# A change to a kernel

A Trainium2 kernel in raw Bass. Each change is traced through the code before it is run; then its result is given, and at the end why.

## The inputs

The reference program's inputs, by name, type and shape:

~~~text
L0_attn_x: float32 [16, 256, 128]
L0_attn_Wq: float32 [4096, 128]
L0_attn_bq: float32 [4096]
L0_attn_Wk: float32 [512, 128]
L0_attn_bk: float32 [512]
L0_attn_Wv: float32 [512, 128]
L0_attn_bv: float32 [512]
L0_attn_Wo: float32 [128, 4096]
L0_attn_bo: float32 [128]
L0_attn_sinks: float32 [64]
L0_ffn_gate_kernel: float32 [128, 16]
L0_ffn_gate_bias: float32 [16]
L0_ffn_w_gate: float32 [16, 128, 64]
L0_ffn_w_up: float32 [16, 128, 64]
L0_ffn_w_down: float32 [16, 64, 128]
L0_ffn_sw_gate: float32 [128, 128]
L0_ffn_sw_up: float32 [128, 128]
L0_ffn_sw_down: float32 [128, 128]
L0_c: float32 [16, 128]
L0_wmod: float32 [128, 768]
L1_attn_wq_lat: float32 [128, 32]
L1_attn_wk_lat: float32 [128, 32]
L1_attn_wv_lat: float32 [128, 32]
L1_attn_wq_heads: float32 [32, 128]
L1_attn_wk_heads: float32 [32, 128]
L1_attn_wv_heads: float32 [32, 128]
L1_attn_w_proj: float32 [128, 128]
L1_attn_b_proj: float32 [128]
L1_ffn_phi_w: float32 [2048, 128]
L1_ffn_phi_b: float32 [2048]
L1_ffn_expert_w: float32 [64, 128, 128]
L1_ffn_expert_b: float32 [64, 128]
L1_c: float32 [16, 128]
L1_wmod: float32 [128, 768]
L2_attn_miu_x: float32 [1, 1, 128]
L2_attn_lambda_: float32 [5, 1, 1, 128]
L2_attn_A_lora: float32 [128, 160]
L2_attn_B_lora: float32 [5, 32, 128]
L2_attn_td_miu: float32 [1, 1, 128]
L2_attn_td_A: float32 [128, 64]
L2_attn_td_B: float32 [64, 128]
L2_attn_u: float32 [2, 64]
L2_attn_Wr: float32 [128, 128]
L2_attn_Wk: float32 [128, 128]
L2_attn_Wv: float32 [128, 128]
L2_attn_Wg: float32 [128, 128]
L2_attn_Wo: float32 [128, 128]
L2_attn_gn_gamma: float32 [128]
L2_attn_gn_beta: float32 [128]
L2_ffn_Wg: float32 [16, 128]
L2_ffn_W1: float32 [16, 128, 128]
L2_ffn_b1: float32 [16, 128]
L2_ffn_W2: float32 [16, 128, 128]
L2_ffn_b2: float32 [16, 128]
L2_ffn_W3: float32 [16, 128, 128]
L2_ffn_b3: float32 [16, 128]
L2_c: float32 [16, 128]
L2_wmod: float32 [128, 768]
L3_attn_Wq: float32 [128, 128]
L3_attn_bq: float32 [128]
L3_attn_Wk: float32 [128, 128]
L3_attn_bk: float32 [128]
L3_attn_Wv: float32 [128, 128]
L3_attn_bv: float32 [128]
L3_attn_Wo: float32 [128, 128]
L3_attn_bo: float32 [128]
L3_ffn_Wg: float32 [8, 128]
L3_ffn_W1: float32 [8, 256, 128]
L3_ffn_W2: float32 [8, 128, 256]
L3_ffn_W3: float32 [8, 256, 128]
L3_c: float32 [16, 128]
L3_wmod: float32 [128, 768]
~~~

## The kernel

This version passes the check below. Parts that the changes do not touch are left out, as marked.

~~~python
from contextlib import ExitStack
import numpy as np
import concourse.bass as bass
from concourse import mybir
F32 = mybir.dt.float32
I32 = mybir.dt.int32
U32 = mybir.dt.uint32
BF16 = mybir.dt.bfloat16
F32R = mybir.dt.float32r
ALU = mybir.AluOpType
ACT = mybir.ActivationFunctionType
AX = mybir.AxisListType.X
P = 128
NB = 16
NT = 32
# ... lines 16 to 41 left out
        self.sem, self.n = sem, 0
    def then(self, inst):
        inst.then_inc(self.sem, 1)
        self.n += 1
        return self.n
    def hold(self, e):
        if self.n:
            e.wait_ge(self.sem, self.n)
class Sig:
    def __init__(self, sem, base):
        self.sem, self.base = sem, base
    def __call__(self, v):
        return self.sem, self.base + v
def past(e, sig, v):
    if v > 0:
        e.wait_ge(sig.sem, sig.base + v)
def done(inst, sig, when=True):
    if when:
        inst.then_inc(sig.sem, 1)
class Region:
    def __init__(self, ap, width_):
        self.ap, self.w, self.at = ap, width_, 0
    def get(self, n):
        a = self.at
        self.at += n
        assert self.at <= self.w, (self.at, self.w)
        return self.ap[:, a:a + n]
    def many(self, n, w):
        return [self.get(w) for _ in range(n)]
# ... lines 71 to 78 left out
def sems(k, kind, **totals):
    out = {}
    for n, total in totals.items():
        key = f"{kind}_{n}"
        if key not in k.counted:
            k.counted[key] = [k.ctx.enter_context(k.nc.semaphore(key)), 0]
        sem, base = k.counted[key]
# ... lines 86 to 91 stand in the diff
    k.counted = {}
    sem = lambda n: ctx.enter_context(nc.semaphore(n))
    one = lambda n: Sig(sem(n), 0)
    k.cd, k.cp, k.ca, k.cq = (Chain(sem(f"s_{n}")) for n in ("dve", "pe", "act", "pool"))
    k.dsem = {n: sem(f"d_{n}") for n in list(PACKS) + ["x", "out"]}
    k.d_row, k.d_add = sem("d_row"), sem("d_add")
    k.d_in = [sem(f"d_in{i}") for i in range(3)]
    k.hrow = nc.dram_tensor("hrow_dram", (NB * 256, 256), F32, kind="Internal").ap()
    k.crow = nc.dram_tensor("crow_dram", (16, NB * 256), F32, kind="Internal").ap()
    sb = lambda n, w: ctx.enter_context(nc.sbuf_tensor(n, [P, w], F32))
    k.X = sb("X", 4096)
    k.HT = sb("HT", 4096)
# ... lines 104 to 106 left out
    k.C_tile = sb("C", width(CONST))
    k.C = views(k.C_tile, CONST)
# ... lines 109 to 117 left out
    k.s_row, k.s_rows = (one(f"s_gate_{n}") for n in ("row", "rows"))
    k.s_mexp, k.s_msT, k.s_mmm, k.s_mod = (one(f"s_mod_{n}") for n in ("exp", "sT", "mm", "mod"))
    k.n_stats = 0
    k.bank = [ctx.enter_context(nc.psum_tensor(f"ps{i}", [P, 512], F32)) for i in range(8)]
    return k
def load(k, e, name, tile):
    w = width(PACKS[name])
    e.dma_start(tile[:, 0:w], k.dram[name][:, :]).then_inc(k.dsem[name], 16)
def transpose(k, e, out, in_):
    return e.transpose(out, in_, k.C["ident"])
# ... lines 128 to 146 left out
def modulation_act(k, m, e):
    e.wait_ge(k.dsem["mods"], 16)
    for l in range(4):
        done(e.activation(m.e1[:, 16 * l:16 * l + 16], m.M[f"c{l}"], ACT.Exp, bias=0.0, scale=-1.0), k.s_mexp, l == 3)
def modulation_pe(k, m, e):
    e.wait_ge(k.dsem["const"], 16)
# ... lines 153 to 167 left out
def modulation_last_dve(k, m, e):
    c = k.cd
    e.wait_ge(k.dsem["const"], 16)
# ... lines 171 to 176 left out
    c.then(e.tensor_scalar(a, g, 0.0, 2.0, ALU.is_ge, ALU.mult))
    c.hold(e)
    c.then(e.tensor_scalar(a, a, -1.0, None, ALU.add))
    c.then(e.scalar_tensor_tensor(out=b, in0=g, scalar=-1.0, in1=g, op0=ALU.mult, op1=ALU.max))
    c.hold(e)
    c.then(e.tensor_scalar(b, b, 0.25, None, ALU.max))
    c.hold(e)
    e.tensor_tensor(g, a, b, ALU.mult).then_inc(k.s_mod.sem, 1)
def gate_rows_plan(k, l, no):
    g = K()
# ... lines 187 to 196 stand in the diff
def gate_rows_act(k, g, e, banks):
    for h in range(4):
        e.wait_ge(*k.s_row(4 * g.no + h + 1))
        e.activation(k.gbbc[:, 512 * h:512 * h + 512], banks[h % 2][:, :], ACT.Copy).then_inc(k.s_rows.sem, 1)
def layernorm_plan(k, l, sub, no, region, th=None):
    n = K()
    n.no, n.s_c, n.th = no, 96 * l + 48 * sub, th
# ... lines 204 to 210 left out
def layernorm_dve(k, n, e, between=None):
# ... lines 212 to 216 left out
    for i in range(NT):
        if i > 7:
            e.wait_ge(*k.s_turned(32 * n.no + i - 7))
        e.tensor_scalar(n.xn[i % 8], k.X[:, i * 128:(i + 1) * 128], n.mean[:, i:i + 1], n.rstd[:, i:i + 1],
                        ALU.subtract, ALU.mult).then_inc(k.s_xn.sem, 1)
        if i == 7 and between is not None:
            between()
def layernorm_pe(k, n, e, logits=None):
# ... lines 225 to 236 left out
    e.activation(n.v1, n.v1, ACT.Sqrt, bias=0.0, scale=1.0).then_inc(k.s_std.sem, 1)
# ... lines 238 to 263 left out
def group_rows_dve(k, n, e, B, js):
    for j in js:
        i = 4 * B + j
        past(e, k.s_turned, (32 * n.no + i - 7) if i > 7 else 0)
        e.tensor_scalar(n.xn[i % 8], k.X[:, i * 128:(i + 1) * 128], n.mean[:, i:i + 1], n.rstd[:, i:i + 1],
                        ALU.subtract, ALU.mult).then_inc(k.s_xn.sem, 1)
# ... lines 270 to 279 left out
def attention_plan(k, l, no, w, t_w):
    a = K()
    a.l, a.w, a.t_w, a.no = l, w, t_w, no
    a.nG, a.HG, a.d, a.CH = 8, 8, 64, 4
    a.scale = a.d ** -0.5
# ... lines 285 to 306 left out
    a.s = sems(k, "a", zero=2, part=4, keys=a.groups // 2, early=u, half=3 * u, merged=2 * u, masked=3 * u, shift=u, sshift=u, exps=u, sexp=u, inv=u, norm=2 * u, turn=2 * u,
# ... lines 308 to 318 left out
def attention_pe(k, a, e):
    s, w = a.s, a.w
    h0 = 16 * a.no
    taken = lambda step, n: a.uses[step, n] + 1
# ... lines 323 to 377 left out
    def values(i):
# ... lines 379 to 416 left out
def attention_dve(k, a, e):
    s, w, c_ = a.s, a.w, k.cd
# ... lines 419 to 421 left out
    e.scalar_tensor_tensor(out=a.isold, in0=k.C["ident"], scalar=-NEG, in1=k.C["mwin"][:, 0:128], op0=ALU.mult,
                           op1=ALU.add).then_inc(s["part"].sem, 1)
    e.tensor_tensor(a.isnew, k.C["ident"], k.C["tri"], ALU.add).then_inc(s["part"].sem, 1)
    for r in range(2):
        rows = slice(64 * r, 64 * r + 64)
# ... lines 427 to 445 left out
                            a.side[:, 256:512].rearrange("p (t w) -> p t w", t=2), bv, ALU.add).then_inc(s["free"].sem, 1)
# ... lines 447 to 449 left out
    old = k.C["mwin"][:, 0:128].unsqueeze(1).broadcast_to([P, 2, 128])
# ... lines 451 to 454 left out
    def mask(i, bank):
        sm, mx = a.Sm[i % 2], a.mxs[i % 4]
# ... lines 457 to 465 left out
    both = lambda ap: ap.rearrange("p (t h) -> p t h", t=2)
# ... lines 467 to 475 left out
    def shift(i):
        ng, tk = a.ngs[i % 4], a.tks[i % 4]
        q0 = 8 * (i // 2 % a.nG) + 4 * (i % 2)
        over = lambda ap: ap[:, q0:q0 + 4].unsqueeze(1).broadcast_to([P, 2, 4])
# ... lines 480 to 533 left out
def attention_act(k, a, e):
# ... lines 535 to 544 left out
    def weights(i, first, last):
        for x in range(first, last):
            c = 4 + x if x < 4 else x - 4
            at, w_ = 128 * x, 128
            done(e.activation(a.Pr[i % 4][:, at:at + w_], a.Sm[i % 2][:, at:at + w_], ACT.Exp,
                              bias=a.ngs[i % 4][:, c:c + 1], scale=a.scale,
                              accum_out=a.dens[i % 4][:, c:c + 1]), s["exps"], x == 7)
    def turned(i):
# ... lines 553 to 586 left out
def attention_pool(k, a, e):
# ... lines 588 to 591 left out
        e.memset(pt[:, 0:1024], 0.0).then_inc(s["zero"].sem, 1)
    for i in range(a.units):
        e.wait_ge(*s["inv"](i + 1))
        for at, c in ((0, 4), (512, 0)):
            pr = a.Pr[i % 4][:, at:at + 512].rearrange("p (h t) -> p h t", h=4)
# ... lines 597 to 602 left out
    a.l, a.no, a.causal, a.w, a.t_w, a.norm = l, no, causal, w, t_w, norm
    a.scale = 8 ** -0.5
# ... lines 605 to 610 left out
    a.whole, a.mb, a.junk = R.many(2, 512), R.many(2, 256), [k.W2[:, 384 * i:384 * i + 384] for i in range(2)]
    a.mx, a.rin = R.many(2, 32), R.many(2, 16)
    a.pick, a.hb = R.get(256).bitcast(BF16), R.get(16).bitcast(BF16)
    a.wo, a.msel, a.rows = R.get(128), R.get(4), [R.many(2, 32) for _ in range(2)]
    a.bga = R.get(16)
    a.mT = [R.get(128).bitcast(BF16) for _ in range(2)]
# ... lines 617 to 670 left out
def heads_pe(k, a, e, steps):
    s, w = a.s, a.w
    e.wait_ge(*a.t_w)
    for step, n in steps:
# ... lines 675 to 680 left out
        elif step == "far":
            b, c = divmod(n, 4)
            q, kk, m, at = *heads_part(a, n), a.mT[b % 2], 256 * (c % 2)
# ... lines 684 to 700 left out
        elif step in ("near0", "near1"):
            b, c = divmod(n, 4)
            q, kk, h, to = *heads_part(a, n), int(step[4]), 256 * (c % 2)
# ... lines 704 to 728 left out
        elif step in ("lat", "q0", "q1", "k0", "k1", "v"):
# ... lines 730 to 755 left out
        elif step in ("nat0", "nat1"):
# ... lines 757 to 787 left out
def heads_enter_dve(k, a, e):
    s, w, c_ = a.s, a.w, k.cd
    e.wait_ge(*a.t_w)
    c_.then(e.tensor_reduce(a.msel, k.C["ident"].rearrange("p (g x t) -> p x g t", g=4, t=2)[:, 0:4, :, :],
                            mybir.AxisListType.XY, ALU.add))
# ... lines 793 to 795 left out
    turned = k.C["ident"].rearrange("p (g c d) -> p c g d", g=2, c=2)
# ... lines 797 to 803 left out
        done(e.tensor_scalar(a.pick[:, 128 * c:128 * c + 128], k.C["ones"], a.msel[:, c:c + 1], -1.0, ALU.mult, ALU.mult),
             s["ready"], c == 3)
def heads_dve(k, a, e, steps):
    s, w, c_ = a.s, a.w, k.cd
    filled = lambda step, n: s["side"](a.uses[step, n] + 1)
    e.wait_ge(*s["ready"](5))
    for step, n in steps:
# ... lines 811 to 819 left out
        elif step in ("near0", "near1"):
            b, c = divmod(n, 4)
            mx = a.mx[b % 2].rearrange("p (q g c) -> p q g c", q=2, g=4)
# ... lines 823 to 834 left out
        elif step in PARTS and not a.causal:
            j, m = int(step[1]), 4 * n + PARTS.index(step)
            past(e, s["low"], m - 1)
            o, free = heads_filled(a, e, step, n)
# ... lines 839 to 841 left out
        elif step == "mb":
            mb = a.mb[n % 2].rearrange("p (x w) -> p x w", w=32)
# ... lines 844 to 851 left out
            e.tensor_tensor(mb[:, :, 1:8:2], m3, mb[:, :, 0:8:2], ALU.subtract).then_inc(s["mb"].sem, 1)
        elif step == "pv":
# ... lines 854 to 856 left out
            o, free = heads_filled(a, e, step, n)
            e.tensor_copy(a.oT[b % 2][:, 256 * c:256 * c + 256], o[:, 0:256]).then_inc(free.sem, 1)
        elif step == "v":
# ... lines 860 to 862 left out
            o, free = heads_filled(a, e, step, n)
# ... lines 864 to 870 left out
        elif step in ("nat0", "nat1"):
# ... lines 872 to 875 left out
            o, free = heads_filled(a, e, step, n)
# ... lines 877 to 879 left out
            e.tensor_tensor(o3, n3[:, :, 0:8], a.rin[qt].unsqueeze(2).broadcast_to([P, 16, 8]),
                            ALU.mult).then_inc(free.sem, 1)
        elif step == "wo":
            o, free = heads_filled(a, e, step, n)
            e.tensor_copy(a.wo, o[:, 0:128]).then_inc(free.sem, 1)
        elif step == "x":
            x = k.X[:, n * 256:n * 256 + 256]
            o, free = heads_filled(a, e, step, n)
            e.tensor_tensor(x, x, o[:, 0:256], ALU.add).then_inc(free.sem, 1)
# ... lines 889 to 892 left out
def heads_act(k, a, e, steps):
# ... lines 894 to 896 left out
    for step, n in steps:
        if step == "ht":
            o, free = heads_filled(a, e, step, n)
            group_out_act(k, a.norm, e, n, o)
            e.wait_ge(*k.s_h(16 * a.no + 2 * n + 2))
            e.nop().then_inc(free.sem, 1)
# ... lines 903 to 909 left out
        elif step == "lat":
            if n >= 2:
                e.wait_ge(*filled("v", n - 2))
            o, free = heads_filled(a, e, step, n)
            e.activation(a.lats[n % 2][0:96, :], o[0:96, 0:256], ACT.Copy, bias=0.0, scale=1.0).then_inc(free.sem, 1)
        elif step in PARTS:
# ... lines 916 to 918 left out
            sign, mask = k.C["split"][:, at:at + 1], k.C["split"][:, at + 1:at + 2]
            past(e, s["far"], 8 * (2 * n + j - 4))
            if a.causal:
                past(e, s["low"], m - 1)
                o, free = heads_filled(a, e, step, n)
                e.activation(a.whole[m % 2], o[:, :], ACT.Copy, bias=0.0, scale=mask)
                e.activation(dst, o[:, :], ACT.Copy, bias=0.0, scale=sign).then_inc(free.sem, 1)
            else:
                e.wait_ge(*heads_taken(a, step, n))
                e.activation(dst, a.whole[m % 2], ACT.Copy, bias=0.0, scale=sign)
                e.activation(a.whole[m % 2], a.whole[m % 2], ACT.Copy, bias=0.0, scale=mask).then_inc(s["high"].sem, 1)
        elif step == "mt":
            past(e, s["far"], 16 * (n - 1))
            o, free = heads_filled(a, e, step, n)
            e.activation(a.mT[n % 2], o[:, 0:256], ACT.Copy, bias=0.0, scale=1.0).then_inc(free.sem, 1)
        elif step == "out":
# ... lines 935 to 938 left out
            o, free = heads_filled(a, e, step, n)
            e.activation(a.yT[n % 2], o[:, 0:256], ACT.Identity, bias=a.bga[:, n:n + 1],
                         scale=k.modT[:, 96 * a.l + 32 + n:96 * a.l + 33 + n]).then_inc(free.sem, 1)
        elif step == "back":
            if n >= 2:
                e.wait_ge(*filled("out", n - 2))
            o, free = heads_filled(a, e, step, n)
            e.activation(a.oc[n % 2], o[:, 0:256], ACT.Copy, bias=0.0, scale=1.0).then_inc(free.sem, 1)
def heads_enter_pool(k, a, e):
    s = a.s
    e.wait_ge(*a.begin)
    for i in range(2):
# ... lines 951 to 953 left out
        e.memset(a.mb[i], 0.0).then_inc(s["ready"].sem, 1)
def heads_pool(k, a, e, steps):
    s = a.s
    for step, n in steps:
        if step in PARTS:
# ... lines 959 to 964 left out
            e.tensor_tensor(dst, a.whole[m % 2], dst.bitcast(F32), ALU.subtract).then_inc(s["low"].sem, 1)
        elif step == "far" and a.causal:
            e.wait_ge(*s["exp"](4 * n + 4))
            p4 = a.PT[n % 2].rearrange("p (g t q) -> p g t q", g=4, q=128)[:, :, 0:4:2, :]
            e.affine_select(p4, p4, [[0, 4], [0, 2], [1, 128]], ALU.is_ge, 0.0, base=0,
                            channel_multiplier=-1).then_inc(s["kept"].sem, 1)
def v3(ap, n):
    return ap.rearrange("p (t e) -> p t e", e=n)
def bc(ap, n):
    return ap.unsqueeze(len(ap.shape)).broadcast_to(list(ap.shape) + [n])
def rank(c, q, vals, n, C, out):
    C4 = C.rearrange("p (t e j) -> p t e j", e=n, j=n)
    for e in range(n):
        if e:
            c.then(q.tensor_tensor(C4[:, :, e, 0:e], vals[:, :, 0:e], vals[:, :, e:e + 1].broadcast_to([P, NT, e]),
                                   ALU.is_ge))
        c.then(q.tensor_tensor(C4[:, :, e, e:n], vals[:, :, e:n], vals[:, :, e:e + 1].broadcast_to([P, NT, n - e]),
                               ALU.is_gt))
    c.hold(q)
    c.then(q.tensor_reduce(out, C4, AX, ALU.add))
def logits_pe(k, f, e):
    n = 8 if f.l == 3 else 16
    wg = f.w["gk"] if f.l == 0 else f.w["wg"]
# ... lines 988 to 994 stand in the diff
    return batch
def gate_groups_plan(k, f, r, big):
    f.comb = v3(r.get(NT * 16), 16)
    n0 = r.at
    f.g = big.get(512), big.get(512), r.get(128), r.get(128), r.get(512), r.get(512), r.get(32), r.get(256).bitcast(BF16)
    f.C = big.get(4096).bitcast(BF16)
    f.one, f.row, f.later = [r.get(64).bitcast(BF16) for _ in range(2)], r.get(64).bitcast(BF16), r.get(256).bitcast(BF16)
    r.at = n0
    f.ranks = k.bank[4]
def gate_groups_pool(k, f, e):
    e.wait_ge(*k.s_aggr(32 * f.no + 32))
    for one, by in zip(f.one, (1.0, -1.0)):
        e.tensor_scalar(one, k.C["ident"], by, None, ALU.mult).then_inc(f.s["ready"].sem, 1)
# ... lines 1008 to 1010 left out
def gate_groups_act(k, f, e):
    e.wait_ge(*f.s["logits"](1))
# ... lines 1013 to 1026 left out
def gate_groups_dve(k, f, q, between):
    c, l, w = k.cd, f.l, f.w
    s, m, g, gr, x_, wt, den, C = f.g
# ... lines 1030 to 1066 left out
    for j in range(15):
        x = 32 * j + 32
        q.tensor_tensor(f.C[:, 512 * j + x:512 * j + 512].rearrange("p (e t) -> p e t", t=NT),
                        m[:, x - 32:x].unsqueeze(1).broadcast_to([P, 15 - j, NT]),
                        m[:, x:512].rearrange("p (e t) -> p e t", t=NT), ALU.is_ge).then_inc(f.s["beats"].sem, 1)
        between(j + 1)
    q.wait_ge(*f.s["ranked"](1))
    c.then(q.scalar_tensor_tensor(out=wt, in0=f.ranks[:, :], scalar=4.0, in1=m, op0=ALU.is_lt, op1=ALU.mult))
# ... lines 1075 to 1085 left out
def fold_plan(k, l, no, gate, t_w, r):
    f = K()
    f.l, f.no, f.gate, f.t_w = l, no, gate, t_w
# ... lines 1089 to 1093 left out
    f.sg = r.many(2, 512)
    f.h = big.many(FOLD_LAG + 2, 512)
    f.big = big
    f.acc, f.turn, f.turned = (k.bank[4], k.bank[5]), k.bank[6], k.bank[7]
    f.w2 = f.w["w2"].rearrange("p (x r d) -> p x r d", x=8, r=2)
    f.crow = k.crow
    f.s = sems(k, "f", logits=1, gexp=1, comb=1, ready=19, beats=15, ranked=1, gated=72, lifted=72, silu=72, hidden=72,
               down=72, sum=8, scaled=64, ct=8, ctp=8, folded=1)
    f.d_co = [Sig(k.dsem[n], 16) for n in ("x", "l0f")]
    f.d_cb = [Sig(k.dsem[n], 16) for n in ("const", "mods", "l0a")]
    f.ends = (k.s_h(16 * no + 16), t_w)
    return f
def fold_rows(k, f, e):
    def put(g):
        e.wait_ge(*f.s["ct"](g + 1))
        e.dma_start(f.crow[:, 512 * g:512 * g + 512], f.cT[g % 2][0:16, :]).then_inc(f.d_co[g % 2].sem, 16)
    put(0)
    for B in range(8):
        e.wait_ge(*f.d_co[B % 2](16 * (B // 2 + 1)))
        for x in range(8):
            u = 8 * B + x
            past(e, f.s["scaled"], u - 2)
            for r in range(2):
                e.dma_start(f.cB[u % 3][64 * r:64 * r + 64, :],
                            f.crow[2 * x + r:2 * x + r + 1, 512 * B:512 * B + 512].broadcast_to([64, 512])).then_inc(
# ... lines 1119 to 1192 left out
def fold_dve(k, f, e):
    s, c_ = f.s, k.cd
# ... lines 1195 to 1208 left out
    def end(B):
        rows = lambda ap: ap.rearrange("p (b t d) -> p b t d", b=2, t=2)
# ... lines 1211 to 1235 left out
        elif B and x_e in (2, 3, 4):
            group_root_dve(k, f.norm, e, B - 1, x_e - 2)
        elif B and x_e in (5, 6):
# ... lines 1239 to 1249 left out
    f.l, f.no, f.gate, f.t_w = l, no, gate, t_w
# ... lines 1251 to 1254 left out
    f.sg, f.ym, f.acc = r.many(3, 512), r.many(2, 512), r.many(2, 512)
# ... lines 1256 to 1268 left out
def moe_pe(k, f, e):
    s, w, l, E = f.s, f.w, f.l, f.E
    for sem, v in f.ends:
        e.wait_ge(sem, v)
    for u in range(8 * E + MOE_LAG):
# ... lines 1274 to 1284 left out
        for g in moe_turns(u):
            if g == 0:
                e.wait_ge(*s["comb"](1))
                e.wait_ge(*k.s_rows(4 * f.gate.no + 4))
# ... lines 1289 to 1322 left out
    for sem, v in f.ends:
# ... lines 1324 to 1341 left out
def moe_dve(k, f, e):
    s, w, l, E, c_ = f.s, f.w, f.l, f.E, k.cd
    for sem, v in f.ends:
        e.wait_ge(sem, v)
    def hidden(u):
# ... lines 1347 to 1350 left out
        e.scalar_tensor_tensor(out=f.h[u % len(f.h)], in0=k.bank[2 * (u % 2) + 1][:, :], scalar=w["b3"][:, x_e:x_e + 1],
                               in1=f.sg[u % 3], op0=ALU.add, op1=ALU.mult).then_inc(s["hidden"].sem, 1)
# ... lines 1353 to 1364 left out
        A = f.acc[B % 2]
# ... lines 1366 to 1392 left out
def moe_pool(k, f, e):
    s, E, l = f.s, f.E, f.l
    gate_groups_pool(k, f, e)
    e.wait_ge(*k.s_rows(4 * f.gate.no + 4))
# ... lines 1397 to 1413 left out
            e.tensor_tensor(x, x, o, ALU.add).then_inc(s["tox" if hb else "scaled"].sem, 1)
def pick_plan(k, l, no, gate, t_w, r):
    f = K()
    f.l, f.no, f.gate, f.t_w = l, no, gate, t_w
# ... lines 1418 to 1424 stand in the diff
    f.lo, f.hi = (r.get(128).bitcast(BF16) for _ in range(2))
    f.nlo, f.nhi, f.ntile = r.get(512).bitcast(BF16), r.get(16).bitcast(BF16), r.get(512).bitcast(BF16)
    f.own = r.get(1)
    f.is_hi, f.planes = r.get(512).bitcast(BF16), r.get(5 * 512).bitcast(BF16)
    f.V = [f.planes[:, 1024 * v:1024 * v + 1024] for v in range(5)]
    f.sums, f.idx, f.wt = r.get(160), r.get(32), r.get(32)
    f.sil = r.many(3, 512)
# ... lines 1432 to 1483 stand in the diff
    e.wait_ge(*s["spread"](1))
    planes = f.planes.rearrange("p (v t h e) -> p v t h e", v=5, h=4, e=8)
    for i in range(NT):
        one = f.is_lo[i % 8].rearrange("p (n e) -> p n e", e=8)
        e.wait_ge(*s["one"](i + 1))
        for x in range(8):
# ... lines 1490 to 1496 stand in the diff
        e.wait_ge(f.d_in[x % 3], 64 * (x // 3 + 1))
        past(e, s["taken"], x + 7)
        for j in range(4):
            done(transpose(k, e, k.bank[6 + x % 2][:, 128 * j:128 * j + 128], f.xg[x % 3][:, 256 * j:256 * j + 128]),
                 s["turned"], j == 3)
        e.wait_ge(*s["taken"](x + 9))
# ... lines 1503 to 1517 left out
def pick_act(k, f, e):
    s = f.s
    for sem, v in f.ends:
        e.wait_ge(sem, v)
    def back(g):
# ... lines 1523 to 1528 stand in the diff
    e.wait_ge(*s["numbers"](1))
    e.activation(f.nlo.rearrange("p (n e) -> p n e", e=8), bc(number, 8), ACT.Copy, bias=0.0, scale=1.0)
    e.activation(f.nhi.rearrange("p (n e) -> p n e", e=8), bc(number[:, 0:4], 8), ACT.Copy, bias=0.0, scale=1.0)
    e.activation(f.ntile.rearrange("p (n e) -> p n e", e=32), bc(number[:, 0:32], 32), ACT.Copy, bias=0.0, scale=128.0)
    e.activation(f.own, k.bank[7][:, 128:129], ACT.Copy, bias=0.0, scale=1.0).then_inc(s["numbered"].sem, 1)
    for g in range(8):
        back(g)
    gate_rows_act(k, f.gate, e, (k.bank[4], k.bank[3]))
    for x in range(8):
        e.wait_ge(*s["turned"](x + 9))
        past(e, s["lifted"], 2 * x - 2)
        e.activation(f.xT[x % 2], k.bank[6 + x % 2][:, :], ACT.Copy, bias=0.0, scale=1.0).then_inc(s["taken"].sem, 1)
        for u in (2 * x, 2 * x + 1):
            e.wait_ge(*s["gated"](u + 1))
            past(e, s["hidden"], u - 2)
            e.activation(f.sil[u % 3], k.bank[2 * (u % 2)][:, :], ACT.Silu, bias=0.0,
                         scale=1.0).then_inc(s["silu"].sem, 1)
# ... lines 1546 to 1601 stand in the diff
    while z < NT:
        c_.hold(q)
        c_.then(q.tensor_copy(half(dst)[:, :, 0:8 * z], half(src)[:, :, 0:8 * z]))
        c_.then(q.tensor_tensor(half(dst)[:, :, 8 * z:256], half(src)[:, :, 8 * z:256], half(src)[:, :, 0:256 - 8 * z],
# ... lines 1606 to 1609 left out
    c_.then(q.tensor_scalar(need, src[:, 248:256], -1.0, 512.0, ALU.mult, ALU.add))
    c_.then(q.tensor_tensor(half(f.pre)[:, :, 8:256], half(f.pre)[:, :, 8:256], half(src)[:, :, 0:248], ALU.add))
    c_.hold(q)
    first, among = f.pre[:, 0:256], f.pre[:, 256:512]
    B = f.slot
# ... lines 1615 to 1621 stand in the diff
    c_.then(q.tensor_tensor(B, A, above, ALU.add))
    c_.hold(q)
    c_.then(q.scalar_tensor_tensor(out=Y, in0=Y, scalar=1.0, in1=B, op0=ALU.add, op1=ALU.mult))
    c_.hold(q)
    slot, low = f.run[:, 0:256].bitcast(I32), f.run[:, 256:512].bitcast(I32)
    c_.then(q.tensor_scalar(slot, Y, -1.0, None, ALU.add))
# ... lines 1628 to 1634 left out
    q.wait_ge(*s["numbered"](1))
# ... lines 1636 to 1641 left out
    q.wait_ge(*s["split"](1))
    for v in range(3):
        m = q.tensor_tensor(at(f.V[2 + v]), at(f.is_hi), each(f.parts[v]), ALU.mult)
        if v == 2:
            m.then_inc(s["spread"].sem, 1)
        else:
            c_.then(m)
    for i in range(NT):
        past(q, s["found"], i - 7)
        q.tensor_tensor(v3(f.is_lo[i % 8], 8), v3(f.nlo, 8),
                        f.lo[:, 8 * i:8 * i + 8].unsqueeze(1).broadcast_to([P, 128, 8]),
                        ALU.is_equal).then_inc(s["one"].sem, 1)
        if i == 3:
            c_.then(q.tensor_tensor(A, E0, B, ALU.mult))
# ... lines 1656 to 1662 stand in the diff
    c_.hold(q)
    v4 = f.sums.rearrange("p (e v h) -> p e v h", v=5, h=4)
    x4 = lambda ap: ap.rearrange("p (e h) -> p e h", h=4)
    q.tensor_tensor(x4(f.idx.bitcast(I32)), v4[:, :, 0], v4[:, :, 1], ALU.add).then_inc(s["place"].sem, 1)
# ... lines 1667 to 1670 left out
    c_.then(q.tensor_tensor(x4(f.wt), x4(f.wt), bc(need, 4), ALU.mult))
# ... lines 1672 to 1683 left out
                                        in0=k.bank[4 + x % 2][:, 128 * j:128 * j + 128],
                                        scalar=f.wt[:, 4 * x + j:4 * x + j + 1],
                                        in1=f.xg[x % 3][:, 256 * j + 128:256 * j + 256], op0=ALU.mult, op1=ALU.mult),
                 s["ys"], j == 3)
# ... lines 1688 to 1693 stand in the diff
        cp.then(e.tensor_copy(f.parts[v], src))
        cp.hold(e)
        if v < 2:
            cp.then(e.tensor_copy(back, f.parts[v]))
            cp.hold(e)
            cp.then(e.tensor_tensor(r, src, back, ALU.subtract))
            cp.hold(e)
            src = r
    e.nop().then_inc(s["split"].sem, 1)
# ... lines 1703 to 1709 left out
    e.wait_ge(f.d_row, 48)
    for x in range(3):
        fetch(x)
    e.wait_ge(k.dsem["out"], 16)
# ... lines 1714 to 1724 left out
def soft_plan(k, no, *t_w):
    f = K()
    f.no, f.w, f.t_w = no, views(k.W1, L1F), t_w
# ... lines 1728 to 1735 left out
    f.bias, f.eighths = k.QK[0:16, 0:2048], k.QK[0:16, 2048:2176]
# ... lines 1737 to 1744 left out
    f.dl, f.mT = rw.many(2, 512), rw.get(512)
    f.mb, f.yo, f.all = rw.many(2, 512), rw.many(2, 512), rw.many(2, 512)
    f.s1 = sems(k, "soft", turned=8, htok_a=4, htok_d=4, bias_a=1, bias_d=1, logits=4 * NT, taken=4 * NT, max=NT, slot=NT,
                shift=NT, exps=NT, inv=NT, soft=NT, gather=NT)
    f.s2 = sems(k, "soft", xt=1, turned=4, stats=1, std=1, norm=1, tanh=1, back=4, copied=4, y=4, yt=4)
    f.s3 = sems(k, "soft", turned=8, mT=8, sel=8, mb=8, logits=128, shift=128, exps=128, added=8, total=8, inv=16, soft=128,
                comb=128, gate=8, x=8)
    f.s3["yt"] = sems(k, "s3", yt=8)["yt"]
# ... lines 1753 to 1755 left out
    for sem, v in f.t_w:
        e.wait_ge(sem, v)
def soft_pe(k, f, e):
    s, w, bank = f.s1, f.w, k.bank
# ... lines 1760 to 1766 left out
    for i in range(NT + 3):
        if i < NT:
# ... lines 1769 to 1775 left out
            for j in range(4):
                e.matmul(bank[j][:, :], k.HT[:, 128 * i:128 * i + 128], w["phi"][:, 512 * j:512 * j + 512], start=False,
                         stop=True).then_inc(s["logits"].sem, 1)
        if i >= 3:
            d = i - 3
            e.wait_ge(*s["soft"](d + 1))
# ... lines 1782 to 1809 left out
    def spread(B):
        e.wait_ge(*s["mT"](B + 1))
        e.matmul(turn[:, :], k.C["sel32"][0:32, :], f.mT[0:32, :], start=True, stop=True).then_inc(s["sel"].sem, 1)
    most(0)
    spread(0)
    for n in range(SOFT_STEPS):
        B, t = divmod(n, 16)
        if n < 128:
            past(e, s["shift"], n - 2)
            e.matmul(bank[n % 3][:, :], w["phi"][:, 128 * t:128 * t + 128], k.HT[:, 512 * B:512 * B + 512], start=True,
                     stop=True).then_inc(s["logits"].sem, 1)
        if t == 1 and 1 <= B <= 8:
# ... lines 1822 to 1824 left out
            e.matmul(bank[3 + b % 2][:, :], k.C["same32"], f.all[b % 2], start=True, stop=True).then_inc(s["total"].sem, 1)
# ... lines 1826 to 1844 left out
    s, w, bank, c_ = f.s1, f.w, k.bank, k.cd
# ... lines 1846 to 1919 left out
            e.tensor_tensor(E_, bank[3 + b % 2][:, :], E_, ALU.mult).then_inc(s["soft"].sem, 1)
# ... lines 1921 to 1928 left out
def soft_act(k, f, e):
    s, w, bank = f.s1, f.w, k.bank
# ... lines 1931 to 1935 left out
    e.activation(f.eighths, k.C["ones"][0:16, :], ACT.Copy, scale=0.125).then_inc(s["bias_a"].sem, 1)
# ... lines 1937 to 1942 left out
                e.activation(f.L[i % 2][:, 512 * j:512 * j + 512], bank[j][:, :], ACT.Copy).then_inc(s["taken"].sem, 1)
# ... lines 1944 to 1956 left out
        e.activation(f.mT[0:32, :], bank[7][0:32, :], ACT.Copy).then_inc(s["mT"].sem, 1)
    def spread(B):
        e.wait_ge(*s["sel"](B + 1))
        past(e, s["shift"], 16 * (B - 1))
        e.activation(f.mb[B % 2], bank[7][:, :], ACT.Copy).then_inc(s["mb"].sem, 1)
# ... lines 1962 to 1982 left out
def soft_pool(k, f, e):
# ... lines 1984 to 1995 left out
            e.tensor_tensor(e3, e3, bc(f.small[4 + d % 2], 32), ALU.mult).then_inc(s["soft"].sem, 1)
    s, cp = f.s3, k.cq
# ... lines 1998 to 2016 left out
    f.no, f.w, f.t_w = no, w, t_w
# ... lines 2018 to 2026 left out
    f.wA, f.dd, f.kk, f.rr, f.vv = r1.get(512), r.many(2, 512), r.many(2, 512), r.many(2, 512), rw.many(2, 512)
# ... lines 2028 to 2035 left out
    for sem, v in f.t_w:
# ... lines 2037 to 2039 left out
def taken(f, B, i):
# ... lines 2041 to 2078 left out
    return k.bank[BACKS[B][i] if B in BACKS else 7]
# ... lines 2080 to 2086 left out
        for j, (rows, c0, c1, a, b) in enumerate(parts):
# ... lines 2088 to 2213 left out
    bank = lambda i: k.bank[4 + (13 * B + i) % 3]
# ... lines 2215 to 2233 left out
    e.activation(d, d, ACT.Exp, scale=-1.0).then_inc(s["decay"].sem, 1)
# ... lines 2235 to 2285 left out
        done(e.activation(c, c, ACT.Identity, scale=f.sd[:, n:n + 1], bias=f.nm[:, n:n + 1]), s["normed"], q == 7)
# ... lines 2287 to 2299 left out
    w, s, c_ = f.w, f.s, k.cd
    x, dx = k.HT[:, 512 * B:512 * B + 512], f.dxa[B % 2]
    bank = lambda i: k.bank[4 + (13 * B + i) % 3]
# ... lines 2303 to 2330 left out
    s, c_ = f.s, k.cd
# ... lines 2332 to 2448 left out
        e.memset(t, 0.0).then_inc(f.s["zero"].sem, 1)
    rwkv_rounds(lambda B: rwkv_front_pool(k, f, e, B), lambda B: rwkv_pairs_pool(k, f, e, B),
                lambda B: rwkv_back_pool(k, f, e, B))
def program(nc, dram, out, phases):
    ctx = ExitStack()
    with ctx:
# ... lines 2455 to 2486 left out
        block = ctx.enter_context(nc.Block())
# ... lines 2488 to 2591 left out
def _constants():
    p = np.arange(128)
    q, kk = p[:, None], np.arange(128)[None, :]
    neg = np.float32(NEG)
    caus = np.where(kk <= q, 0, neg)
    old = np.where(kk > q, 0, neg)
# ... lines 2598 to 2603 left out
    sel = np.zeros((128, 128))
    sel[:32] = (p[None, :] % 32) == np.arange(32)[:, None]
    low = np.stack([(p // 8) % 2 == 1, (p // 16) % 2 == 1], 1)
    split = np.stack([2 * low[:, 0] - 1, low[:, 0], 2 * low[:, 1] - 1, low[:, 1]], 1)
# ... lines 2608 to 2638 left out
    A = {n: np.asarray(v) for n, v in i.items()}
# ... lines 2640 to 2711 left out
~~~

## The check

Each version is built for the chip and then run in the instruction-level simulator with its race detector on. The run must end, and the outputs must be finite and agree with the reference within bounds. A version can fail by a data race, a semaphore race, a deadlock, NaN or inf, wrong values, a read of memory that it has not written, or a refusal by the build. The simulator fills memory that was never written with NaN and refuses most reads of bytes that still belong to an earlier tile.

## Change 1, to the kernel above

~~~diff
--- before.py
+++ after.py
@@ -86,6 +86,8 @@
         out[n] = Sig(sem, base)
         k.counted[key][1] = base + total
     return out
+def again(k, kind, **names):
+    return {n: sems(k, kind, **{old: total})[old] for n, (old, total) in names.items()}
 def setup(nc, ctx, dram, out):
     k = K()
     k.nc, k.ctx, k.dram, k.out = nc, ctx, dram, out
@@ -187,10 +189,10 @@
     g.l, g.no = l, no
     g.col = k.modT[:, 96 * l + 80:96 * l + 96]
     return g
-def gate_rows_pe(k, g, e, hs, banks):
+def gate_rows_pe(k, g, e, hs, banks, js=range(4)):
     for h in hs:
         past(e, k.s_rows, 4 * g.no + h - 1)
-        for j in range(4):
+        for j in js:
             b = 4 * h + j
             done(e.matmul(banks[h % 2][:, 128 * j:128 * j + 128], g.col[:, b:b + 1].broadcast_to([P, 128]),
                           k.C["ident"], start=True, stop=True), k.s_row, j == 3)
@@ -988,7 +990,13 @@
     def batch(b):
         if b == 0:
             e.wait_ge(*f.ends[1])
+            if f.l == 3:
+                e.wait_ge(*f.s["spread_out"](1))
         e.wait_ge(*k.s_h(16 * f.no + b + 1))
+        if f.l == 3:
+            done(e.matmul(k.bank[4][:, 0:256], f.spread[:, 15 - b:143 - b], k.HT[:, 256 * b:256 * b + 256], start=(b == 0),
+                          stop=(b == NB - 1)), f.s["logits"], b == NB - 1)
+            return
         for i in (2 * b, 2 * b + 1):
             done(e.matmul(k.bank[4][:, n * i:n * i + n], k.HT[:, 128 * i:128 * i + 128], wg, start=True, stop=True),
                  f.s["logits"], i == NT - 1)
@@ -1418,7 +1426,10 @@
     f.w = views(k.W1, L3F)
     f.hrow, f.flat = k.hrow, k.out.rearrange("b t d -> (b t) d")
     f.S, f.Y, f.A, f.E0 = r.many(4, 256)
-    f.sg, f.kk, f.t, f.cd, f.pr, f.thr, f.mx, f.need, f.c8, f.top = r.many(10, 8)
+    f.mx, f.need, f.c8 = r.many(3, 8)
+    f.rows, f.crow = r.get(256), r.get(2)
+    f.sg, f.kk, f.pr, f.thr, f.mrow, f.zero = r.many(6, 1)
+    f.state, f.ways, f.mask = r.get(2), r.many(2, 4), r.get(2)
     f.two, f.run, f.dst, f.pre = r.many(4, 512)
     f.back, f.rest, f.slot = r.many(3, 256)
     f.parts = [r.get(128).bitcast(BF16) for _ in range(3)]
@@ -1432,52 +1443,69 @@
     free = Region(k.W1[:, width(L3F):width(L1F)], width(L1F) - width(L3F))
     f.is_lo = [free.get(512).bitcast(BF16) for _ in range(8)]
     f.xT = free.many(2, 512)
+    f.spread, f.block, f.same = free.get(144), free.get(128), free.get(64).bitcast(BF16)
     low = Region(k.W2, width(L2F))
     f.hx = low.get(4096)
     f.ys = low.many(2, 512)
     third = Region(k.W3, width(SM))
     f.h, f.xg = third.many(4, 512), third.many(3, 1024)
     f.s = sems(k, "f", logits=1, gexp=1, gated=16, lifted=16, silu=16, hidden=16, down=8)
-    f.s |= sems(k, "p", asked=COUNTS + 4, answered=COUNTS + 4, shifted=1, numbers=1, numbered=1, turned=16, taken=16, split=1,
+    f.s |= again(k, "soft", by_pool=("gather", 2), by_dve=("sel", 4), by_pe=("mT", 3), stored=("mb", 1))
+    f.s |= sems(k, "p", asked=COUNTS + 2, answered=COUNTS + 2, shifted=1, numbers=1, numbered=1, turned=16, taken=16, split=1,
                 spread=1, one=NT, found=NT, place=1, ys=8)
+    nth = lambda n, i: Sig(f.s[n].sem, f.s[n].base + i)
+    f.s |= {"spread_out": nth("by_pool", 0), "built": nth("by_pool", 1)}
+    f.s |= {"placed": nth("by_dve", 0), "peaked": nth("by_dve", 1), "top": nth("by_dve", 2), "edged": nth("by_dve", 3)}
+    f.s |= {"mirrored": nth("by_pe", 0), "peaks": nth("by_pe", 1), "edge": nth("by_pe", 2)}
     f.d_row, f.d_add = k.d_row, k.d_add
     f.d_in = k.d_in
     f.ends = (k.s_h(16 * no + 16), t_w)
     return f
 COUNTS = 32
 def pick_rows(k, f, e):
+    e.wait_ge(*f.s["taken"](8))
+    e.dma_start(f.hrow.rearrange("(i p) d -> p i d", p=128)[:, :, 0:128],
+                f.hx.rearrange("p (i d) -> p i d", d=128)).then_inc(f.d_row, 16)
     e.wait_ge(*k.s_rows(4 * f.gate.no + 4))
     for j in range(2):
         e.dma_start(f.hrow.rearrange("(b t p) d -> p b t d", t=2, p=128)[:, :, j, 128:256],
                     k.gbbc[:, :].rearrange("p (b d) -> p b d", d=128)).then_inc(f.d_row, 16)
-    e.wait_ge(*f.s["taken"](8))
-    e.dma_start(f.hrow.rearrange("(i p) d -> p i d", p=128)[:, :, 0:128],
-                f.hx.rearrange("p (i d) -> p i d", d=128)).then_inc(f.d_row, 16)
-def pick_back(k, f, e, g):
+def pick_back(k, f, e, g, js):
     past(e, f.s["taken"], g - 3)
-    for j in range(4):
+    for j in js:
         i = 4 * g + j
         done(transpose(k, e, k.bank[g % 4][:, 128 * j:128 * j + 128], k.HT[:, 128 * i:128 * i + 128]), f.s["turned"], j == 3)
 def pick_pe(k, f, e):
     s, w, banks = f.s, f.w, (k.bank[5], k.bank[6])
     for sem, v in f.ends:
         e.wait_ge(sem, v)
-    e.wait_ge(*s["asked"](1))
-    transpose(k, e, banks[0][0:8, 0:128], f.mx).then_inc(s["answered"].sem, 1)
-    e.wait_ge(*s["asked"](2))
-    e.matmul(banks[1][:, 0:8], k.C["ones"][0:8, :], f.top[0:8, :], start=True, stop=True).then_inc(s["answered"].sem, 1)
-    e.matmul(k.bank[7][:, 0:128], k.C["ones"], k.C["tri"], start=True, stop=True)
-    e.matmul(k.bank[7][:, 128:256], k.C["tri"], k.C["ones"], start=True, stop=True).then_inc(s["numbers"].sem, 1)
+    e.wait_ge(*s["placed"](1))
+    for j in range(2):
+        done(transpose(k, e, k.bank[4][:, 256 + 128 * j:384 + 128 * j], f.rows[:, 128 * j:128 * j + 128]), s["mirrored"], j == 1)
+    e.wait_ge(*s["built"](1))
     for n in range(COUNTS):
-        e.wait_ge(*s["asked"](n + 3))
-        e.matmul(banks[n % 2][:, 0:8], k.C["ones"], f.c8, start=True, stop=True).then_inc(s["answered"].sem, 1)
-        if 1 <= n <= 8:
-            pick_back(k, f, e, n - 1)
-        elif 9 <= n <= 12:
-            if n == 9:
+        e.wait_ge(*s["asked"](n + 1))
+        e.matmul(banks[n % 2][:, 0:1], f.same, f.crow[:, n % 2:n % 2 + 1].bitcast(BF16)[:, 1:2], start=True,
+                 stop=True).then_inc(s["answered"].sem, 1)
+        if n == 0:
+            e.wait_ge(*s["peaked"](1))
+            transpose(k, e, k.bank[3][:, 0:128], f.mrow.broadcast_to([P, 128])).then_inc(s["peaks"].sem, 1)
+        elif n == 1:
+            e.matmul(k.bank[7][:, 0:128], k.C["ones"], k.C["tri"], start=True, stop=True)
+        elif n == 2:
+            e.matmul(k.bank[7][:, 128:256], k.C["tri"], k.C["ones"], start=True, stop=True).then_inc(s["numbers"].sem, 1)
+        elif n <= 18:
+            if n == 3:
+                e.wait_ge(*s["top"](1))
+            pick_back(k, f, e, (n - 3) // 2, (0, 1) if n % 2 else (2, 3))
+        elif n <= 26:
+            if n == 19:
                 e.wait_ge(*s["taken"](8))
-            gate_rows_pe(k, f.gate, e, (n - 9,), (k.bank[4], k.bank[3]))
-    e.wait_ge(*s["asked"](COUNTS + 3))
+                e.wait_ge(*s["stored"](1))
+            gate_rows_pe(k, f.gate, e, ((n - 19) // 2,), (k.bank[4], k.bank[3]), (0, 1) if n % 2 else (2, 3))
+    e.wait_ge(*s["edged"](1))
+    transpose(k, e, k.bank[3][:, 0:128], f.thr.broadcast_to([P, 128])).then_inc(s["edge"].sem, 1)
+    e.wait_ge(*s["asked"](COUNTS + 1))
     e.matmul(banks[0][:, :], k.C["tri"], f.two, start=True, stop=True)
     e.matmul(banks[1][:, :], k.C["ones"], f.two, start=True, stop=True).then_inc(s["answered"].sem, 1)
     e.wait_ge(*s["numbered"](1))
@@ -1490,7 +1518,7 @@
             done(e.matmul(k.bank[7][:, 20 * x:20 * x + 20], one[:, :, x], planes[:, :, i, :, x],
                           start=(i == 0 and x == 0), stop=(i == NT - 1 and x == 7)), s["found"], x == 7)
         if i == 8:
-            e.wait_ge(*s["asked"](COUNTS + 4))
+            e.wait_ge(*s["asked"](COUNTS + 2))
             e.matmul(k.bank[6][:, 0:8], k.C["ones"], f.c8, start=True, stop=True).then_inc(s["answered"].sem, 1)
     e.wait_ge(*s["place"](1))
     for x in range(8):
@@ -1523,6 +1551,11 @@
         e.wait_ge(*s["turned"](g + 1))
         e.activation(f.hx[:, 512 * g:512 * g + 512], k.bank[g % 4][:, :], ACT.Copy, bias=0.0,
                      scale=1.0).then_inc(s["taken"].sem, 1)
+    e.wait_ge(*s["mirrored"](1))
+    for j in range(2):
+        done(e.activation(f.S.rearrange("p (b j e) -> p j e b", j=2, e=8)[:, j],
+                          k.bank[4][:, 256 + 128 * j:384 + 128 * j].rearrange("p (e b) -> p e b", b=16), ACT.Copy, bias=0.0,
+                          scale=1.0), s["stored"], j == 1)
     e.wait_ge(*s["shifted"](1))
     e.activation(f.E0, f.E0, ACT.Exp, bias=0.0, scale=1.0).then_inc(s["gexp"].sem, 1)
     number = k.bank[7][:, 0:128]
@@ -1546,56 +1579,64 @@
 def pick_dve(k, f, q):
     c_, s, banks = k.cd, f.s, (k.bank[5], k.bank[6])
     S, Y, A, E0 = f.S, f.Y, f.A, f.E0
-    sg, kk, t, cd, pr, thr, mx, need, c8 = f.sg, f.kk, f.t, f.cd, f.pr, f.thr, f.mx, f.need, f.c8
+    sg, kk, pr, need, c8 = f.sg, f.kk, f.pr, f.need, f.c8
     e_t = lambda ap: ap.rearrange("p (t e) -> p e t", e=8)
     over = lambda ap: ap.unsqueeze(1).broadcast_to([P, NT, 8])
+    of_expert = lambda bank: bank[:, 0:128].rearrange("p (e b) -> p e b", b=16)
     for sem, v in f.ends:
         q.wait_ge(sem, v)
+    c_.then(q.memset(f.zero, 0.0))
+    c_.then(q.memset(f.state, 0.0))
     q.wait_ge(*s["logits"](1))
-    c_.then(q.tensor_copy(S, k.bank[4][:, 0:256]))
-    c_.hold(q)
-    q.tensor_reduce(mx, e_t(S), AX, ALU.max).then_inc(s["asked"].sem, 1)
-    q.wait_ge(*s["answered"](1))
-    c_.then(q.tensor_reduce(thr[0:8, 0:1], banks[0][0:8, 0:128], AX, ALU.max))
-    c_.hold(q)
-    q.tensor_scalar(f.top[0:8, 0:8], k.C["ident"][0:8, 0:8], thr[0:8, 0:1], None, ALU.mult).then_inc(s["asked"].sem, 1)
-    q.wait_ge(*s["answered"](2))
-    c_.then(q.tensor_copy(mx, banks[1][:, 0:8]))
-    c_.hold(q)
-    q.tensor_tensor(v3(E0, 8), v3(S, 8), over(mx), ALU.subtract).then_inc(s["shifted"].sem, 1)
+    q.tensor_copy(f.rows, k.bank[4][:, 0:256]).then_inc(s["placed"].sem, 1)
+    q.wait_ge(*s["placed"](1))
     n = [0]
-    def count(src3, against):
+    def count(values, against):
         c_.hold(q)
-        c_.then(q.tensor_tensor(v3(A, 8), src3, over(against), ALU.is_ge))
-        c_.hold(q)
-        q.tensor_reduce(c8, e_t(A), AX, ALU.add).then_inc(s["asked"].sem, 1)
+        q.tensor_scalar(A, values, against, None, ALU.is_ge, ALU.add,
+                        accum_out=f.crow[:, n[0] % 2:n[0] % 2 + 1]).then_inc(s["asked"].sem, 1)
         n[0] += 1
-        q.wait_ge(*s["answered"](n[0] + 2))
-        return banks[(n[0] - 1) % 2][:, 0:8]
-    c_.then(q.memset(t, 0.0))
-    c = count(v3(S, 8), t)
+    def counted():
+        q.wait_ge(*s["answered"](n[0]))
+        return banks[(n[0] - 1) % 2][:, 0:1]
+    count(f.rows, f.zero)
+    q.tensor_reduce(f.mrow, f.rows, AX, ALU.max).then_inc(s["peaked"].sem, 1)
+    c = counted()
     c_.then(q.tensor_scalar(pr, c, 511.5, None, ALU.is_ge))
     c_.hold(q)
     c_.then(q.tensor_scalar(sg, pr, 2.0, -1.0, ALU.mult, ALU.add))
     c_.then(q.tensor_scalar(kk, pr, 512.0 - 3585.0, 3585.0, ALU.mult, ALU.add))
     c_.hold(q)
-    c_.then(q.tensor_tensor(v3(Y, 8), v3(S, 8), over(sg), ALU.mult))
-    ti, ci, pi = t.bitcast(I32), cd.bitcast(I32), pr.bitcast(I32)
+    c_.then(q.tensor_scalar(Y, f.rows, sg, None, ALU.mult))
+    now = f.state
+    c_.then(q.tensor_scalar(now[:, 1:2].bitcast(I32), now[:, 0:1].bitcast(I32), 1 << 30, None, ALU.bitwise_or))
     for bit in range(30, -1, -1):
+        count(Y, now[:, 1:2])
+        way = f.ways[bit % 2]
+        w, lower = way.bitcast(I32).rearrange("p (x c) -> p x c", c=2), way.rearrange("p (x c) -> p x c", c=2)
+        c_.then(q.tensor_copy(lower[:, :, 0], now))
+        if bit:
+            c_.then(q.tensor_scalar(w[:, :, 1], now.bitcast(I32), 1 << (bit - 1), None, ALU.bitwise_or))
+        else:
+            c_.then(q.tensor_copy(lower[:, :, 1], now))
+        if bit == 30:
+            q.wait_ge(*s["peaks"](1))
+            q.tensor_reduce(f.mx, of_expert(k.bank[3]), AX, ALU.max).then_inc(s["top"].sem, 1)
+        c = counted()
+        c_.then(q.tensor_tensor(f.mask.bitcast(I32), c.broadcast_to([P, 2]), kk.broadcast_to([P, 2]), ALU.is_ge))
         c_.hold(q)
-        c_.then(q.tensor_scalar(ci, ti, 1 << bit, None, ALU.bitwise_or))
-        c = count(v3(Y, 8), cd)
-        c_.then(q.tensor_tensor(pi, c, kk, ALU.is_ge))
-        c_.hold(q)
-        c_.then(q.copy_predicated(t, pi, cd))
+        c_.then(q.copy_predicated(way[:, 0:2], f.mask.bitcast(I32), way[:, 2:4]))
+        now = way[:, 0:2]
     c_.hold(q)
-    c_.then(q.tensor_tensor(thr, t, sg, ALU.mult))
-    c_.hold(q)
+    q.tensor_tensor(f.thr, now[:, 0:1], sg, ALU.mult).then_inc(s["edged"].sem, 1)
+    q.wait_ge(*s["stored"](1))
+    q.wait_ge(*s["edge"](1))
+    thr = of_expert(k.bank[3])[:, :, 0]
     above, equal = f.two[:, 0:256], f.two[:, 256:512]
     c_.then(q.tensor_tensor(v3(above, 8), v3(S, 8), over(thr), ALU.is_gt))
     q.tensor_tensor(v3(equal, 8), v3(S, 8), over(thr), ALU.is_equal).then_inc(s["asked"].sem, 1)
     half = lambda ap: ap.rearrange("p (x c) -> p x c", x=2)
-    q.wait_ge(*s["answered"](COUNTS + 3))
+    q.wait_ge(*s["answered"](COUNTS + 1))
     c_.then(q.tensor_copy(f.run, banks[1][:, :]))
     c_.then(q.tensor_copy(f.pre, banks[0][:, :]))
     z, src, dst = 1, f.run, f.dst
@@ -1615,7 +1656,7 @@
     c_.then(q.tensor_tensor(v3(A, 8), v3(among, 8), over(need), ALU.is_lt))
     c_.then(q.tensor_tensor(v3(Y, 8), v3(among, 8), over(need), ALU.min))
     c_.hold(q)
-    q.wait_ge(*s["asked"](COUNTS + 3))
+    q.wait_ge(*s["asked"](COUNTS + 1))
     c_.then(q.tensor_tensor(A, A, equal, ALU.mult))
     c_.then(q.tensor_tensor(Y, Y, first, ALU.add))
     c_.hold(q)
@@ -1656,7 +1697,7 @@
             c_.hold(q)
             q.tensor_reduce(c8, e_t(A), AX, ALU.add).then_inc(s["asked"].sem, 1)
         if i == 20:
-            q.wait_ge(*s["answered"](COUNTS + 4))
+            q.wait_ge(*s["answered"](COUNTS + 2))
             c_.then(q.reciprocal(need, k.bank[6][:, 0:8]))
     q.wait_ge(*s["found"](NT))
     c_.then(q.tensor_copy(f.sums, k.bank[7][:, 0:160]))
@@ -1688,6 +1729,21 @@
 def pick_pool(k, f, e):
     s, cp = f.s, k.cq
     r, back = f.rest, f.back
+    e.wait_ge(k.dsem["l3f"], 16)
+    cp.then(e.memset(f.spread, 0.0))
+    cp.hold(e)
+    e.tensor_copy(f.spread[:, 0:128].rearrange("p (e b) -> p e b", b=16)[:, :, 15], f.w["wg"]).then_inc(s["spread_out"].sem, 1)
+    cp.then(e.memset(f.block, 1.0))
+    cp.hold(e)
+    cp.then(e.affine_select(f.block, f.block, [[-16, 8], [0, 16]], ALU.is_ge, 0.0, base=0, channel_multiplier=1))
+    cp.hold(e)
+    cp.then(e.affine_select(f.block, f.block, [[16, 8], [0, 16]], ALU.is_ge, 0.0, base=15, channel_multiplier=-1))
+    cp.hold(e)
+    e.tensor_copy(f.same, f.block).then_inc(s["built"].sem, 1)
+    e.wait_ge(*s["stored"](1))
+    e.wait_ge(*s["top"](1))
+    e.tensor_tensor(v3(f.E0, 8), v3(f.S, 8), f.mx.unsqueeze(1).broadcast_to([P, NT, 8]), ALU.subtract).then_inc(
+        s["shifted"].sem, 1)
     e.wait_ge(*s["gexp"](1))
     src = f.E0
     for v in range(3):
~~~

### Trace

1. Hunks in order.
 - `again`: maps new names onto further counts of existing semaphores.
 - `gate_rows_pe`: gains `js`, so a row may be issued in two halves.
 - `logits_pe`: layer 3 accumulates 16 matmuls into bank 4 columns 0:256, using `f.spread`.
 - `pick_plan`: `rows`, `crow`, `mrow`, `zero`, `state`, `ways`, `mask`, `spread`, `block` and `same` are added; several [P,8] tiles are dropped. `gather`, `sel`, `mT`, `mb` of "soft" are reused; `asked`/`answered` shrink by 2.
 - `pick_rows`: the `hx` DMA moves ahead of the two `gbbc` DMAs.
 - `pick_back`/`pick_pe`: mirror transposes into bank 4 256:512, one-column counts in banks 5/6, a peaks transpose and later an edge transpose in bank 3, half-sized interleaved pieces.
 - `pick_act`: copies the mirror to `S`.
 - `pick_dve`: new search; threshold read from bank 3.
 - `pick_pool`: builds `spread` and `same`, computes `E0`.

2. Spread logits: does every row land where it is read? Pool zeroes 144 columns, then column 16e+15 receives `wg` column e. The slice is `15 - b:143 - b`. For b=0 it is 15:143, so output row 16e is nonzero; for b=7, 8:136, row 16e+7; for b=15, 0:128, row 16e+15. Only b=0 has `start`, so the other batches add zero to rows not theirs. `spread_out` follows the Pool copy and is waited at b=0. Values hold.

3. Semaphore reuse: can one wait be met by another engine's increment? `placed`, `peaked`, `top`, `edged` are base+1 to base+4, all raised by DVE in that program order. `mirrored`, `peaks`, `edge` are PE in order; `spread_out`, `built` are Pool in order; `stored` is ACT. Bases come from `k.counted` after the earlier totals, so the soft phase's counts are below them. The plan calls' order is in left-out lines; nothing printed contradicts it.

4. Counting arithmetic: is the bfloat16 view exact? `crow` holds a count over 256 columns, an integer from 0 to 256, whose float32 low half is zero; `[:, 1:2]` of the bitcast is the high half. `same` holds 16x16 blocks of ones, one for each g: the first `affine_select` keeps p >= 16g, the second p <= 16g+15. The matmul therefore sums the 16 rows of one expert, at most 4096, in float32.

5. Search state. Initially `now` = (0, 1<<30). At bit 30, `way` = (0, 1<<29, 1<<30, 1<<30|1<<29); a true mask copies columns 2:4 over 0:2. At bit 0 column 1 copies `now`. The final `now[:, 0:1]` is the threshold. The `hold` before `copy_predicated` covers the copies and mask, and the `hold` opening the next `count` covers the predicated copy. `crow` slot n%2 is rewritten only after `answered` of the earlier use. Banks 5 and 6 alternate; the PE write of count n+2 follows an ask issued after a hold over the reader of count n.

6. Deadlock? DVE asks 1 and 2; PE answers n=0 after `built`, then waits `peaked`, which DVE raises before `counted()`. DVE at bit 30 waits `peaks` before `top`, and PE has issued that transpose by then. ACT waits `mirrored`, raises `stored`, waits `shifted`; Pool needs `stored` and `top`. ACT then needs `numbers`, raised at n=2 by PE after its matmul. `pick_back` from n=3 needs `top(1)` and `taken(g-3)`. n=19 needs `taken(8)` and `stored(1)`. No cycle appears.

7. Bank 4. The mirror transposes wait `placed(1)`, after DVE copied 0:256. ACT's read waits `mirrored`. Gate rows reuse bank 4 from n=19 after `e.wait_ge(*s["stored"](1))`. This bank closes.

8. Bank 3, first uses. Peaks transpose at n=0; DVE reads it and raises `top`; `pick_back` for g=3 (n=9) comes after the `top` wait at n=3. ACT drains g=3 and g=7, and `taken(8)` is waited at n=19. Closed up to there.

9. Bank 3, gate rows. `banks = (k.bank[4], k.bank[3])`, so h=1 (n=21,22) and h=3 (n=25,26) write all 512 columns of bank 3. For h=3 the guard is `past(e, k.s_rows, 4 * g.no + h - 1)`, value 4no+2: ACT has finished h=0 and h=1. ACT later reads h=3 with `e.activation(k.gbbc[:, 512 * h:512 * h + 512], banks[h % 2][:, :], ACT.Copy)` and raises `s_rows` to 4no+4.

10. Does the edge transpose wait for that read? The lines are `e.wait_ge(*s["edged"](1))` and `transpose(k, e, k.bank[3][:, 0:128], f.thr.broadcast_to([P, 128]))`. Between n=26 and there PE waits only `asked(28)` to `asked(32)`. Those and `edged` come from DVE, whose loop waits on `answered`, `peaks` and its own chain. After the loop it raises `edged` before it even waits on `stored`. No path from ACT's h=3 copy to `edged` exists: `s_rows(4no+4)` is waited in `pick_rows`, not by PE or DVE here. `numbered`, waited by PE after the edge, is raised by ACT before `gate_rows_act`.

11. Is the overlap real memory? ACT reads bank 3 columns 0:512 on 128 partitions and PE writes 0:128 of the same bank: same bytes. The Trainium skill's PSUM page says the engines need semaphore guarding by bank × quadrant, and that TensorE writing while ScalarE reads one bank collides. Five count round trips usually let ACT finish, but ACT may lag arbitrarily behind. In the passing code no such write followed the gate rows before a `taken` wait; the edge write is new.

12. Remaining: `E0` on Pool follows `stored` and `top`; `exp` follows `shifted`. The `gbbc` DMAs wait the full `s_rows`; `d_row` still totals 48. Pool's early write of `spread` into the W1 tail waits only `l3f`; the load's own guard is in left-out lines.

13. Weighing: values and progress hold as traced. The unordered pair on bank 3, ACT's copy of gate row h=3 against PE's edge transpose, is missing its ordering on every schedule, so the forecast is that the race detector reports it. The doubt is whether the time gap hides it.

Verdict before the run: it fails with a data race (chance of passing: 17 in 100).

### Result

The version failed with a data race.

~~~text
PsumBankConflict: PSUM bank conflict (core 0): PE WRITE(ps3) and the earlier Activation READ(ps3) both use PSUM bank 3, partitions 0-31, and nothing orders them: the earlier instruction is Activation instruction #4884 and engine PE is only synchronized with Activation instructions through #4882.
Prior Instruction I-54600 : ACT Activation wait:S[s_gate_row]>=12 out=[dt.float32@gbbc_set+1536:[[2048, 128], [1, 512]]] in=[dt.float32@ps3_set:[[512, 128], [1, 512]], 0, 1, 0] func=ActivationFunctionType.Copy  update:S[s_gate_rows]++1
Current Instruction I-24342 :  PE Matmult wait:S[soft_sel]>=12 out=[dt.float32@ps3_set:[[512, 128], [1, 128]]] in=[dt.float32@C_set:[[2180, 128], [1, 128]], dt.float32@T_set+1309:[[11028, 128], [0, 128]]] start_tensor_calc=True stop_tensor_calc=True is_transpose=True tile_size=(128, 128) tile_position=(0, 0)  update:S[soft_mT]++1
~~~

## Trying a fix

Steps 9 to 11 found this. `s_gate_row>=12` is ACT #4884, the `h=3` copy; PE knows only #4882, `h=1`. The PE line, waiting `soft_sel>=12` (`edged`), is the edge transpose. It needs the full `s_rows` count first; bank 4's later reuse follows `taken(x + 9)`.

~~~diff
--- before.py
+++ after.py
@@ -1504,4 +1504,5 @@
                 e.wait_ge(*s["stored"](1))
             gate_rows_pe(k, f.gate, e, ((n - 19) // 2,), (k.bank[4], k.bank[3]), (0, 1) if n % 2 else (2, 3))
+    e.wait_ge(*k.s_rows(4 * f.gate.no + 4))
     e.wait_ge(*s["edged"](1))
     transpose(k, e, k.bank[3][:, 0:128], f.thr.broadcast_to([P, 128])).then_inc(s["edge"].sem, 1)
~~~

The wait orders PE after ACT's last read of bank 3, so the reported pair closes. No cycle should follow: PE has by then issued every gate row and transpose ACT needs, and `shifted` and `numbers` need no `edge`. No count or space total changes. The remaining risk is a second fault later in the run, in the threshold use or in left-out lines, which this report hid; that risk is moderate to small. Chance of passing: 84 in 100.

The patched version passed the check.

The pass confirms that the missing wait was the fault and that the added one brings no deadlock; the patched version was not run on a chip. It cures: the last count of `s_rows` comes from the `h=3` copy itself. What it gives up is the overlap of that copy with the edge transpose. The cause's remark on bank 4's later reuse rests partly on left-out lines, since the PE writes that `k.bank[4 + x % 2]` is read after are not printed.

## Why change 1 failed

The rule is that a PE write into a PSUM bank has to be ordered, directly or through other waits, after the other engine's earlier reads of that bank in the same 32-partition quadrants. A count raised by an earlier copy of the same alternation does not cover it, and DVE counts that do not depend on the read cannot stand in for it.

The gate copy also stands in the passing kernel. There the printed PE writes after the gate rows use banks 5, 6 and 7 until `taken(x+9)`, which ACT raises after `gate_rows_act`. A run of the failing version on the chip could return wrong data (not tried): the Trainium skill's PSUM page says such a meeting in one bank and quadrant raises `PSUM_COLLISION` and corrupts the read.

The trace in hindsight. The forecast was right. Steps 9 and 10 decided it, and both hold.

Step 3 left the semaphore bases to unseen plan calls. The message's `soft_sel` >= 12 equals 8 + 4, with `sel=8` in `soft_plan`, so the reused count starts where the trace put it. Step 12's doubt about Pool's early write into the W1 tail rests on left-out lines; the patched version keeps that write and passed the check.

To carry over. When a change adds a TensorE write to a PSUM bank that other work already fills and drains, find the drain's last read on the other engine and check that the writer's waits reach that very read, not an earlier one in the same alternation.
